# Graph-attention and slice-attention kernel: sorted rows loaded in a new layout, slice sums produced already transposed, mask bias in bf16

A Trainium2 kernel in Tile, reviewed for correctness before it was run.

## The reference

~~~python
import numpy as np
import jax
import jax.numpy as jnp
def _softmax(x, axis=-1):
    return jax.nn.softmax(x, axis=axis)
def _gelu(x):
    return jax.nn.gelu(x, approximate=True)
def _silu(x):
    return jax.nn.silu(x)
def _sigmoid(x):
    return jax.nn.sigmoid(x)
def _layernorm(x, axis=-1, eps=1e-5):
    m = jnp.mean(x, axis=axis, keepdims=True)
    v = jnp.var(x, axis=axis, keepdims=True)
    return (x - m) / jnp.sqrt(v + eps)
def _scatter_add(tgt, idx, src, axis=0):
    return tgt.at[idx].add(src)
def _segment_sum(src, seg, n):
    return jax.ops.segment_sum(src, seg, n)
kernel_name = 'mk_adj_ffn_d1_adj_256_0109b4'
def setup_inputs(seed: int = 0):
    np.random.seed(seed)
    _w = jnp.asarray
    def _rec_inputs():
        import jax
        import jax.numpy as jnp
        _gk = jax.random.key(seed)
        x = -0.0002928 + 1 * jax.random.normal(jax.random.fold_in(_gk, 1), (32, 512, 256), jnp.float32)
        _a = jax.random.bernoulli(jax.random.fold_in(_gk, 2), 0.015625, (512, 512))
        adj = _a.astype(jnp.int32)
        return x, adj
    x, adj = _rec_inputs()
    def _L0_gnn_setup():
        import jax, jax.numpy as jnp
        import numpy as np
        ALPHA = 0.2
        NEG_INF = -9000000000000000.0
        def _gat(inp, adj_mask, W, a):
            h = jnp.matmul(inp, W)
            F_ = h.shape[-1]
            f1 = jnp.matmul(h, a[:F_, 0])
            f2 = jnp.matmul(h, a[F_:, 0])
            e = jax.nn.leaky_relu(f1[:, :, None] + f2[:, None, :], ALPHA)
            if adj_mask is not None:
                e = jnp.where(adj_mask[None, :, :] > 0, e, NEG_INF)
            att = jax.nn.softmax(e, axis=2)
            h_prime = jnp.einsum('bij,bjf->bif', att, h)
            return jax.nn.elu(h_prime)
        key = jax.random.key(seed)
        ks = jax.random.split(key, 10)
        B, N, Fin, H, O = (16, 1024, 256, 512, 256)
        def xavier(k, shape):
            fan_in, fan_out = (shape[0], shape[-1])
            bound = 1.414 * np.sqrt(6.0 / (fan_in + fan_out))
            return jax.random.uniform(k, shape, jnp.float32, -bound, bound)
        return {'x': jax.random.normal(ks[0], (B, N, Fin), jnp.float32), 'adj': jax.random.randint(ks[1], (N, N), 0, 2, jnp.int32), 'mlp1_w': xavier(ks[2], (Fin, H)), 'mlp1_b': jnp.zeros((H,), jnp.float32), 'mlp2_w': xavier(ks[3], (H, O)), 'mlp2_b': jnp.zeros((O,), jnp.float32), 'W_fc': xavier(ks[4], (H, H)), 'a_fc': xavier(ks[5], (2 * H, 1)), 'W_hand': xavier(ks[6], (O, O)), 'a_hand': xavier(ks[7], (2 * O, 1))}
    _L0_gnn_all = _L0_gnn_setup()
    _L0_gnn_in = {k: v for k, v in _L0_gnn_all.items() if k in ('mlp1_w', 'mlp1_b', 'mlp2_w', 'mlp2_b', 'W_fc', 'a_fc', 'W_hand', 'a_hand', )}
    del _L0_gnn_all
    def _L0_ffn_setup():
        import jax, jax.numpy as jnp
        import numpy as np
        DIM = 256
        H = 8
        D = 64
        G = 64
        INNER = H * D
        SCALE = D ** (-0.5)
        key = jax.random.key(seed)
        ks = jax.random.split(key, 12)
        B, N = (4, 16384)
        x = jax.random.normal(ks[0], (B, N, DIM), dtype=jnp.float32)
        s = lambda fan_in: 1.0 / np.sqrt(fan_in)
        W_fx = jax.random.normal(ks[1], (DIM, INNER), dtype=jnp.float32) * s(DIM)
        b_fx = jnp.zeros((INNER,), dtype=jnp.float32)
        W_x = jax.random.normal(ks[2], (DIM, INNER), dtype=jnp.float32) * s(DIM)
        b_x = jnp.zeros((INNER,), dtype=jnp.float32)
        A = jax.random.normal(ks[3], (G, D), dtype=jnp.float32)
        Q, _ = jnp.linalg.qr(A.T)
        W_slice = Q[:, :G].astype(jnp.float32)
        b_slice = jnp.zeros((G,), dtype=jnp.float32)
        W_q = jax.random.normal(ks[4], (D, D), dtype=jnp.float32) * s(D)
        W_k = jax.random.normal(ks[5], (D, D), dtype=jnp.float32) * s(D)
        W_v = jax.random.normal(ks[6], (D, D), dtype=jnp.float32) * s(D)
        W_out = jax.random.normal(ks[7], (INNER, DIM), dtype=jnp.float32) * s(INNER)
        b_out = jnp.zeros((DIM,), dtype=jnp.float32)
        temperature = jnp.ones((1, H, 1, 1), dtype=jnp.float32) * 0.5
        return {'x': x, 'W_fx': W_fx, 'b_fx': b_fx, 'W_x': W_x, 'b_x': b_x, 'W_slice': W_slice, 'b_slice': b_slice, 'W_q': W_q, 'W_k': W_k, 'W_v': W_v, 'W_out': W_out, 'b_out': b_out, 'temperature': temperature}
    _L0_ffn_all = _L0_ffn_setup()
    _L0_ffn_in = {k: v for k, v in _L0_ffn_all.items() if k in ('W_fx', 'b_fx', 'W_x', 'b_x', 'W_slice', 'b_slice', 'W_q', 'W_k', 'W_v', 'W_out', 'b_out', 'temperature', )}
    del _L0_ffn_all
    return {
        "x": x,
        "adj": adj,
        "L0_gnn_mlp1_w": _L0_gnn_in["mlp1_w"],
        "L0_gnn_mlp1_b": _L0_gnn_in["mlp1_b"],
        "L0_gnn_mlp2_w": _L0_gnn_in["mlp2_w"],
        "L0_gnn_mlp2_b": _L0_gnn_in["mlp2_b"],
        "L0_gnn_W_fc": _L0_gnn_in["W_fc"],
        "L0_gnn_a_fc": _L0_gnn_in["a_fc"],
        "L0_gnn_W_hand": _L0_gnn_in["W_hand"],
        "L0_gnn_a_hand": _L0_gnn_in["a_hand"],
        "L0_ffn_W_fx": _L0_ffn_in["W_fx"],
        "L0_ffn_b_fx": _L0_ffn_in["b_fx"],
        "L0_ffn_W_x": _L0_ffn_in["W_x"],
        "L0_ffn_b_x": _L0_ffn_in["b_x"],
        "L0_ffn_W_slice": _L0_ffn_in["W_slice"],
        "L0_ffn_b_slice": _L0_ffn_in["b_slice"],
        "L0_ffn_W_q": _L0_ffn_in["W_q"],
        "L0_ffn_W_k": _L0_ffn_in["W_k"],
        "L0_ffn_W_v": _L0_ffn_in["W_v"],
        "L0_ffn_W_out": _L0_ffn_in["W_out"],
        "L0_ffn_b_out": _L0_ffn_in["b_out"],
        "L0_ffn_temperature": _L0_ffn_in["temperature"],
    }
def reference(x, adj, L0_gnn_mlp1_w, L0_gnn_mlp1_b, L0_gnn_mlp2_w, L0_gnn_mlp2_b, L0_gnn_W_fc, L0_gnn_a_fc, L0_gnn_W_hand, L0_gnn_a_hand, L0_ffn_W_fx, L0_ffn_b_fx, L0_ffn_W_x, L0_ffn_b_x, L0_ffn_W_slice, L0_ffn_b_slice, L0_ffn_W_q, L0_ffn_W_k, L0_ffn_W_v, L0_ffn_W_out, L0_ffn_b_out, L0_ffn_temperature):
    import jax
    import jax.numpy as jnp
    def _L0_gnn_ref(x, adj, mlp1_w, mlp1_b, mlp2_w, mlp2_b, W_fc, a_fc, W_hand, a_hand):
        import jax, jax.numpy as jnp
        import numpy as np
        ALPHA = 0.2
        NEG_INF = -9000000000000000.0
        def _gat(inp, adj_mask, W, a):
            h = jnp.matmul(inp, W)
            F_ = h.shape[-1]
            f1 = jnp.matmul(h, a[:F_, 0])
            f2 = jnp.matmul(h, a[F_:, 0])
            e = jax.nn.leaky_relu(f1[:, :, None] + f2[:, None, :], ALPHA)
            if adj_mask is not None:
                e = jnp.where(adj_mask[None, :, :] > 0, e, NEG_INF)
            att = jax.nn.softmax(e, axis=2)
            h_prime = jnp.einsum('bij,bjf->bif', att, h)
            return jax.nn.elu(h_prime)
        out = jax.nn.relu(jnp.matmul(x, mlp1_w) + mlp1_b)
        residual = out
        out = _gat(jax.nn.relu(out), None, W_fc, a_fc)
        out = jax.nn.elu(out) + residual
        out = jax.nn.relu(jnp.matmul(out, mlp2_w) + mlp2_b)
        residual = out
        out = _gat(jax.nn.relu(out), adj, W_hand, a_hand)
        out = jax.nn.elu(out) + residual
        return jax.nn.relu(out)
    def _L0_ffn_ref(x, W_fx, b_fx, W_x, b_x, W_slice, b_slice, W_q, W_k, W_v, W_out, b_out, temperature):
        import jax, jax.numpy as jnp
        import numpy as np
        DIM = 256
        H = 8
        D = 64
        G = 64
        INNER = H * D
        SCALE = D ** (-0.5)
        B, N, _ = x.shape
        fx_mid = (x @ W_fx + b_fx).reshape(B, N, H, D).transpose(0, 2, 1, 3)
        x_mid = (x @ W_x + b_x).reshape(B, N, H, D).transpose(0, 2, 1, 3)
        temp = jnp.clip(temperature, 0.1, 5.0)
        slice_weights = jax.nn.softmax((x_mid @ W_slice + b_slice) / temp, axis=-1)
        slice_norm = slice_weights.sum(axis=2)
        slice_token = jnp.einsum('bhnc,bhng->bhgc', fx_mid, slice_weights)
        slice_token = slice_token / (slice_norm[..., None] + 1e-05)
        q = slice_token @ W_q
        k = slice_token @ W_k
        v = slice_token @ W_v
        attn = jax.nn.softmax(jnp.einsum('bhgc,bhkc->bhgk', q, k) * SCALE, axis=-1)
        out_slice = jnp.einsum('bhgk,bhkc->bhgc', attn, v)
        out_x = jnp.einsum('bhgc,bhng->bhnc', out_slice, slice_weights)
        out_x = out_x.transpose(0, 2, 1, 3).reshape(B, N, INNER)
        return out_x @ W_out + b_out
    x = x + _L0_gnn_ref(_layernorm(x, axis=-1), adj, L0_gnn_mlp1_w, L0_gnn_mlp1_b, L0_gnn_mlp2_w, L0_gnn_mlp2_b, L0_gnn_W_fc, L0_gnn_a_fc, L0_gnn_W_hand, L0_gnn_a_hand)
    x = x + _L0_ffn_ref(_layernorm(x, axis=-1), L0_ffn_W_fx, L0_ffn_b_fx, L0_ffn_W_x, L0_ffn_b_x, L0_ffn_W_slice, L0_ffn_b_slice, L0_ffn_W_q, L0_ffn_W_k, L0_ffn_W_v, L0_ffn_W_out, L0_ffn_b_out, L0_ffn_temperature)
    return x
~~~

## The kernel before

This version passed the check below.

Parts that the change does not touch are left out, as marked.

~~~python
from contextlib import ExitStack
import concourse.bass as bass
import concourse.tile as tile
from concourse import mybir
from concourse._compat import with_exitstack
from concourse.bass_types import dram_disjoint_views
F32 = mybir.dt.float32
I32 = mybir.dt.int32
AF = mybir.ActivationFunctionType
OP = mybir.AluOpType
AX = mybir.AxisListType
ENGINES = ("tensor", "vector", "scalar", "gpsimd", "sync")
TURNS = {
    "load": -742.6, "norm1": -217.3, "mlp1": 743.3, "h": 847.3, "factors": 855.6, "p": 885,
    "table": 895, "pv": 910, "o1": 925, "mlp2": 936, "h2": 962, "e": 970, "p2": 590, "pv2": 1012,
    "norm2": 1050, "w": 1070, "sums": 1076, "s1T": 1084, "tokens": 1155, "att": 78.2,
    "vo": 523.7, "gg": 243.7, "out": 1168,
}
PERIOD, SPARE = 91.72, 0.01
HEAD = (
    (243, -394, 14, 0, 2, 2, 0, 38, -6, -57, -26, -306, -182, 126, -448, -107, 24, -145, -19,
     984, -3, -394, 7),
    (-86, 191, -245, 43, 3, -49, 0, 0, 187, -87, -24, 282, -45, 0, -140, -297, 924, -29, 7, 0,
     21, -410, -757),
    (0, -12, 458, 33, 0, 23, 0, -538, 0, -933, -32, 0, 724, -118, -26, -35, 487, -576, -1224,
     125, 0, -2, -1),
)
TAIL = (
    (9, -189, 0, 1, 0, 710, 0, -45, -103, -26, -185, -41, 0, 510, -99, 6, 0, -90, 581, 0, 15,
     209, 0),
    (108, -81, 0, 1, -49, 31, 0, -115, 202, -383, 0, 0, 6, 17, -64, 590, 1127, 26, -44, -68, 9,
     -11, 325),
    (207, 9, 610, 12, -3, 56, 0, 140, -80, -21, 0, -139, -238, 66, 676, 2, -3, -3, 134, 14, 0,
     68, -217),
)
SAMPLE, SETUP = 8, 15.0
FLIPPED = ("xn", "u", "e", "o2", "w", "xn2", "s1")
P, Q = 128, 32
ALPHA = 0.2
SMALL, GAP = 1e-22, 1e-30
MASKED = -4.5e16
class Recorder:
    SIGNAL = 0.06
    DRAIN = 0.17
    ISSUE, BEGIN, LAND, BEHIND = 0.45, 2.2, 0.0, 3.6
    SWITCH = 0.1
    INDEXED = 1.5
    KEPT = 1
    AHEAD = 3
    def __init__(self, nc):
        self.nc, self.ops, self.logs, self.age, self.step = nc, [], {}, -1, ""
        self.joint, self.stand = False, {}
        for engine in ENGINES:
            setattr(self, engine, _Recording(self, engine))
    def _region(self, ap):
        if ap.space == bass.MemoryType.PSUM:
            return 0, P, 1
        if ap.space == bass.MemoryType.DRAM:
            parts, first, start, rest = 1, 0, ap.offset, ap.ap
        else:
            (pitch, parts), *rest = ap.ap
            first, start = divmod(ap.offset, pitch)
        unit = 128 if ap.space == bass.MemoryType.DRAM else 64
        starts, run = [start], 1
        for step, count in rest:
            if step == 1:
                run = count
            elif step:
                starts = [s + step * i for s in starts for i in range(count)]
        bits = 0
        for s in starts:
            for w in range(s // unit, (s + run - 1) // unit + 1):
                bits |= 1 << w
        return first, first + parts, bits
    def take(self, engine, method, args, kwargs):
        outs, ins = list(args[:1]), [x for x in args[1:] if isinstance(x, bass.AP)]
        for key, x in kwargs.items():
            if isinstance(x, bass.IndirectOffsetOnAxis):
                x = x.ap
            if isinstance(x, bass.AP):
                x = self.stand.get(x.tensor.name, x)
                (outs if key in ("out", "accum_out") else ins).append(x)
        op = _Op(engine, method, args, kwargs, self.age, self.step, len(self.ops))
        op.joint = self.joint
        op.mode = (0, 0)
        if engine == "tensor" and outs[0].ap[0][1] < P:
            op.mode = (ins[0].ap[0][1], outs[0].ap[0][1])
        op.cost, op.lag = self._cost(op, outs[0], ins)
        before = {}
        for aps, writes in ((ins, False), (outs, True)):
            for ap in aps:
                if not hasattr(ap.tensor, "tag"):
                    continue
                lo, hi, bits = self._region(ap)
                log = self.logs.setdefault(ap.tensor.name, _Log(ap, self.age))
                if log not in op.logs:
                    op.logs.append(log)
# ... lines 98 to 112 left out
    def _cost(self, op, out, ins):
        def words(ap):
            return ap.size() // ap.ap[0][1]
        n = words(out)
        if op.method == "indirect_dma_start":
            side = next(ap for ap in (out, *ins) if ap.space != bass.MemoryType.DRAM)
            op.moving = 4.0 * side.size() / 262144
            return self.INDEXED, self.INDEXED
        if op.method == "dma_start":
            side = next(ap for ap in (out, *ins) if ap.space != bass.MemoryType.DRAM)
            kb = out.size() / 256
            if side.ap[0][1] <= P // 4:
                op.moving = 0.3 + max(0.0, 1.08 * (kb / 128 - 1))
            else:
# ... lines 127 to 269 left out
class _Log:
    def __init__(self, ap, age):
        tensor = ap.tensor
        self.name, self.tag, self.bufs = tensor.name, tensor.tag, tensor.tag_meta.bufs
# ... lines 274 to 317 left out
):
    B, N, D = x.shape
    HID = mlp1_w.shape[1]
    HH = HID // 2
    NT = N // P
    KD = D // P
    KH = HID // P
    HEADS = temperature.shape[1]
    G = W_slice.shape[1]
    C = W_slice.shape[0]
    INNER = HEADS * C
    NP = INNER // P
    assert G == C == 64 and HEADS * G == 512 and N == 512 and HID == 512 and D == 256
    nc = Recorder(tc.nc)
    sbuf = ctx.enter_context(tc.tile_pool(name="sbuf", bufs=1))
    psum = ctx.enter_context(tc.tile_pool(name="psum", bufs=1, space=bass.MemoryType.PSUM))
    dram = ctx.enter_context(tc.tile_pool(name="dram", bufs=1, space=bass.MemoryType.DRAM))
    def ts(i, n=P):
        return slice(i * n, (i + 1) * n)
    def new(name, shape, bufs=1, tag=None, dtype=F32):
        return sbuf.tile(list(shape), dtype, name=name, tag=tag or name, bufs=bufs)
    def mm_tile(shape):
        return psum.tile(shape, F32, tag="mm", name="mm", bufs=5)
    def tr_tile(shape):
        return psum.tile(shape, F32, tag="tr", name="tr", bufs=3)
    def sm_tile(shape):
        return tr_tile(shape)
    EDGES = (0, B - 1)
    def flip(src, dst):
        nc.vector.transpose(dst, src.rearrange("p (c i) -> p c i", i=Q))
    def by_dma(what, b):
        return what in FLIPPED and b not in EDGES
    def gather(what, stage, dst):
        blocks, width = stage.shape[1:]
        scr = dram.tile([blocks, Q, P // Q, width], F32, name="scr", tag=f"scr_{what}", bufs=2)
# ... lines 353 to 358 left out
        )
    def swapped(cols):
        return cols.rearrange("p (t a i) -> p a t i", t=NT, i=Q)
    def med(name, shape=(P, 4, 256)):
        return new(name, shape, bufs=2, tag="med")
    def row(name, shape=(P, 512), tag=None):
        return new(name, shape, bufs=2, tag=tag)
    def small(name, shape, dtype=F32):
        return new(name, shape, bufs=3, dtype=dtype)
    def bcast_dram(ap, n):
        return bass.AP(tensor=ap.tensor, offset=ap.offset, ap=[[0, P], [1, n]])
    xt = {}
# ... lines 371 to 396 left out
    def logits(a, width):
# ... lines 398 to 402 left out
        for k in range(width // P):
            for s in range(2):
                scr = row("m")
                if width == HID:
                    w_k, wa = wfc[:, k, :, :HH], wfc[:, k, s, HH : HH + 1]
                    a_s = ab[:, s, :].rearrange("p (s f) -> p s f", s=2)
                    scr_k = scr.rearrange("p (s f) -> p s f", s=2)
                else:
                    w_k, wa = wh[:, k, :D], wh[:, k, D + s : D + s + 1]
                    a_s, scr_k = ab[:, s, :D], scr[:, :D]
                nc.vector.scalar_tensor_tensor(
                    scr_k, w_k, 1.0, a_s, op0=OP.mult, op1=OP.mult, accum_out=wa
                )
    logits(a_fc, HID)
    nc.step = "setup"
    w2 = new("w2", [P, KH, D])
    nc.sync.dma_start(w2, mlp2_w.rearrange("(k p) f -> p k f", p=P))
    b2 = new("b2", [P, KD])
    nc.sync.dma_start(b2, mlp2_b.rearrange("(m p) -> p m", p=P))
    wh = new("wh", [P, KD, D + 2])
    nc.sync.dma_start(wh[:, :, :D], W_hand.rearrange("(k p) f -> p k f", p=P))
    logits(a_hand, D)
    wfx = new("wfx", [P, KD, INNER])
    nc.sync.dma_start(wfx, W_fx.rearrange("(k p) f -> p k f", p=P))
    def less_last(w, source, bias):
        last = row("m")
        nc.sync.dma_start(last, bcast_dram(source[D - 1], INNER))
        for k in range(KD):
            nc.vector.tensor_tensor(w[:, k, :], w[:, k, :], last, op=OP.subtract)
        nc.sync.dma_start(w[P - 1 : P, KD - 1, :], bias.rearrange("(p f) -> p f", p=1))
    less_last(wfx, W_fx, b_fx)
    bout = new("bout", [P, D])
    nc.sync.dma_start(bout, bcast_dram(b_out, D))
    nc.vector.tensor_scalar(bout, bout, 1.0 / HEADS, None, op0=OP.mult)
    before = new("before", [P, 2 * N - P])
    nc.gpsimd.memset(before, GAP)
# ... lines 439 to 449 left out
        out=rows, in_=rows, compare_op=OP.is_ge, fill=0.0, base=Q - 1,
        pattern=[[Q, P // Q]], channel_multiplier=-1,
    )
    tri = new("tri", [P, 2, Q])
    nc.gpsimd.memset(tri, 1.0)
    nc.gpsimd.affine_select(
        out=tri[:, 0], in_=tri[:, 0], compare_op=OP.is_ge, fill=0.0, base=0,
        pattern=[[-1, Q]], channel_multiplier=1,
    )
    nc.gpsimd.affine_select(
        out=tri[:, 1], in_=tri[:, 1], compare_op=OP.is_gt, fill=0.0, base=0,
        pattern=[[1, Q]], channel_multiplier=-1,
    )
    for r in range(1, P // Q):
        nc.sync.dma_start(tri[ts(r, Q)], tri[:Q])
    digits = new("digits", [P, 4])
    number = new("number", [P, 1], dtype=I32)
    nc.gpsimd.iota(number, pattern=[[0, 1]], base=0, channel_multiplier=1)
    left = new("left", [P, 1])
    nc.vector.tensor_copy(left, number)
    nc.vector.memset(digits, 0.0)
    for d, (unit, n) in enumerate(((Q, 4), (8, 4), (4, 2))):
        digit = digits[:, d : d + 1]
        for k in range(1, n):
            nc.vector.scalar_tensor_tensor(
                digit, left, float(k * unit), digit, op0=OP.is_ge, op1=OP.add
            )
        nc.vector.scalar_tensor_tensor(left, digit, -float(unit), left, op0=OP.mult, op1=OP.add)
    of_s, of_t = digits[:, 3:4], digits[:, 2:3]
    nc.vector.tensor_scalar(of_s, of_t, -1.0, 1.0, op0=OP.mult, op1=OP.add)
    nc.vector.tensor_scalar(left, left, digits[:, 0:1], 4.0, op0=OP.subtract, op1=OP.mult)
    nc.vector.tensor_tensor(left, left, digits[:, 1:2], op=OP.add)
    carry = new("carry", [P, 2, NT])
    for c in range(NT):
        for s, (op, of) in enumerate(((OP.is_gt, of_s), (OP.is_lt, of_t))):
            nc.vector.tensor_scalar(
                carry[:, s, c : c + 1], left, float(c), of, op0=op, op1=OP.mult
            )
    neg1 = new("neg1", [P, 1])
    nc.vector.memset(neg1, -1.0)
    mhalf = new("mhalf", [P, NT])
    nc.vector.memset(mhalf, -0.5)
    mbias = new("mbias", [P, NT, N])
    weff = new("weff", [P, KD, INNER])
    wvo = new("wvo", [P, NP, D])
    wqk = new("wqk", [P, P])
    adjt = new("adjt", [P, NT, N], tag="wT", dtype=I32)
    for t in range(NT):
        nc.sync.dma_start(
            adjt[ts(t, Q)], adj.rearrange("(a i t) j -> t i a j", t=NT, i=Q)[t]
        )
    for t in range(NT):
        nc.vector.tensor_scalar(
            mbias[:, t, :].rearrange("p (a t i) -> p a t i", t=NT, i=Q),
            adjt[:, t, :].rearrange("p (a i t) -> p a t i", t=NT, i=Q), 0.0, None, op0=OP.is_gt,
        )
        nc.vector.tensor_scalar(
            mbias[:, t, :], mbias[:, t, :], -1.0, -MASKED, op0=OP.add, op1=OP.mult
        )
    temp = new("temp", [P, HEADS])
    nc.sync.dma_start(temp, bcast_dram(temperature, HEADS))
    nc.vector.tensor_scalar(temp, temp, 0.1, 5.0, op0=OP.max, op1=OP.min)
    rtemp = new("rtemp", [P, HEADS])
    nc.vector.reciprocal(rtemp, temp)
    rtemp_b = rtemp[:, :, None].to_broadcast([P, HEADS, G])
    setup = new("setup", [P, 7, P], tag="p2T")
    free = iter(range(7))
    def twice(src):
        t = setup[:, next(free), :]
        nc.vector.memset(t, 0.0)
        for s in range(2):
            nc.sync.dma_start(t[ts(s, C), ts(s, C)], src)
        return t
    def twice_transposed(src):
        pt = tr_tile([P, P])
        nc.tensor.transpose(pt, twice(src), ident)
        tT = setup[:, next(free), :]
        nc.scalar.copy(tT, pt)
        return tT
    ws2 = twice(W_slice)
    wx = new("wx", [P, KD, INNER], tag="med", bufs=2)
    nc.sync.dma_start(wx, W_x.rearrange("(k p) f -> p k f", p=P))
    less_last(wx, W_x, b_x)
    bsl = new("bsl", [P, G])
    nc.gpsimd.memset(bsl, 0.0)
    nc.sync.dma_start(bsl[P - 1 : P], b_slice.rearrange("(p f) -> p f", p=1))
    for k in range(KD):
        pt = tr_tile([P, INNER])
        for p in range(NP):
            nc.tensor.transpose(pt[:, ts(p)], wx[:, k, ts(p)], ident)
        wxT = row("u")
        nc.scalar.copy(wxT, pt)
        pw = mm_tile([P, INNER])
        for p in range(NP):
            nc.tensor.matmul(pw[:, ts(p)], wxT[:, ts(p)], ws2, start=True, stop=True)
        weff3 = weff[:, k, :].rearrange("p (h g) -> p h g", g=G)
        pw3 = pw.rearrange("p (h g) -> p h g", g=G)
        if k < KD - 1:
            nc.vector.tensor_tensor(weff3, pw3, rtemp_b, op=OP.mult)
            continue
        nc.vector.tensor_tensor(
            weff3, pw3, bsl[:, None, :].to_broadcast([P, HEADS, G]), op=OP.add
        )
        nc.vector.tensor_tensor(weff3, weff3, rtemp_b, op=OP.mult)
    wqT = twice_transposed(W_q)
    wkT = twice_transposed(W_k)
    pw = mm_tile([P, P])
    nc.tensor.matmul(pw, wqT, wkT, start=True, stop=True)
    nc.vector.tensor_copy(wqk, pw)
    wo = new("wo", [P, NP, D], tag="med", bufs=2)
    for a in range(2):
        for s in range(2):
            nc.sync.dma_start(
                wo[ts(a, C), s::2, :],
                W_out.rearrange("(b a s c) f -> a s c b f", a=2, s=2, c=C)[a, s],
            )
    wv2T = twice_transposed(W_v)
    for p in range(NP):
        pv = mm_tile([P, D])
        nc.tensor.matmul(pv, wv2T, wo[:, p, :], start=True, stop=True)
        nc.vector.tensor_copy(wvo[:, p, :], pv)
    def layernorm(src, dst, name, width=D):
        st = small(name + "_st", [P, NT, tc.nc.vector.BN_STATS_DIM])
        mv = small(name + "_mv", [P, NT, tc.nc.vector.BN_AGGR_DIM])
        for t in range(NT):
            nc.vector.bn_stats(st[:, t, :], src[:, t, :])
        for t in range(NT):
            nc.vector.bn_aggr(mv[:, t, :], st[:, t, :])
        rstd = small(name + "_rstd", [P, NT])
        nc.gpsimd.tensor_scalar(rstd, mv[:, :, 1], 1e-5, None, op0=OP.add)
        nc.gpsimd.tensor_tensor(rstd, rstd, mhalf, op=OP.pow)
        for t in range(NT):
            nc.vector.tensor_scalar(
                dst[:, t, :width], src[:, t, :width], mv[:, t, 0:1], rstd[:, t : t + 1],
                op0=OP.subtract, op1=OP.mult,
            )
    def transpose_features(what, b, src, dst, swap):
        if by_dma(what, b):
            stage = new(what + "_stage", [P, D // Q, P], tag="stage4")
            for t in range(NT):
                flip(src[:, t, :D], stage[:, :, ts(t, Q)])
            gather(what, stage, dst)
            return
        for k in range(KD):
            pt = tr_tile([P, N])
            for t in range(NT):
                nc.tensor.transpose(pt[:, ts(t)], src[:, t, ts(k)], ident)
            if swap:
                nc.scalar.copy(dst[:, k, :].rearrange("p (a t i) -> p a t i", t=NT, i=Q), swapped(pt))
            else:
                nc.scalar.copy(dst[:, k, :], pt)
    def elu_elu(parts, m, u):
        (v0, rd0, cols0), (v1, rd1, cols1) = parts
        nc.vector.tensor_scalar(u[:, cols0], v0, rd0, None, op0=OP.mult)
        nc.scalar.activation(u[:, cols1], v1, AF.Copy, scale=rd1)
        nc.vector.tensor_scalar(m, u, 0.0, None, op0=OP.min)
        nc.scalar.activation(m, m, AF.Exp)
        nc.scalar.activation(m, m, AF.Exp, bias=neg1)
        nc.vector.scalar_tensor_tensor(u, m, -1.0, u, op0=OP.add, op1=OP.max)
    TB = 3
    def weights(ex, f2, f2m):
        nc.vector.tensor_scalar(ex[:, 0], f2, f2m, None, op0=OP.subtract)
        nc.vector.tensor_scalar(ex[:, 1], f2, f2m, ALPHA, op0=OP.subtract, op1=OP.mult)
        nc.scalar.activation(ex, ex, AF.Exp)
    def tall(name, shape):
        return new(name, shape, bufs=TB, tag="tb")
    def sorted_attention(b, h, f1, f2, f2m, beta, o0T):
        W = HID + 1
        halves = (slice(0, HH + 1), slice(HH + 1, W))
        key = small("key", [P, NT])
        nc.vector.scalar_tensor_tensor(key, f2, -1.0, f2, op0=OP.mult, op1=OP.max)
        nc.vector.scalar_tensor_tensor(key, key, SMALL, f2, op0=OP.is_ge, op1=OP.mult)
        pt = tr_tile([P, N])
        for i in range(NT):
            nc.tensor.transpose(pt[:, ts(i)], key[:, i : i + 1].to_broadcast([P, P]), ident)
        keys = row("keys", tag="m")
        nc.scalar.copy(keys, pt)
        rank, above = small("rank", [P, NT]), small("above", [P, NT])
        for t in range(NT):
            at = N - P - t * P
            nc.vector.scalar_tensor_tensor(
                row("less", tag="m"), keys, key[:, t : t + 1], before[:, at : at + N],
                op0=OP.subtract, op1=OP.is_lt, accum_out=rank[:, t : t + 1],
            )
        ranks, cuts = small("ranks", [P, NT], I32), small("cuts", [P, NT], I32)
        nc.vector.tensor_copy(ranks, rank)
        for t in range(NT):
            nc.scalar.activation(
                row("more", tag="u"), keys, AF.Sign, bias=f1[:, t : t + 1],
                accum_out=above[:, t : t + 1],
            )
        nc.vector.tensor_scalar(above, above, -0.5, N / 2.0, op0=OP.mult, op1=OP.add)
        nc.vector.tensor_scalar(cuts, above, N - 1.0, 0.0, op0=OP.min, op1=OP.max)
        low = small("low", [P, NT])
        nc.vector.tensor_scalar(low, f1, f2m, 0.0, op0=OP.add, op1=OP.max)
        nc.scalar.activation(low, low, AF.Exp, scale=-beta)
        nc.vector.memset(f1, 1.0)
        pile = dram.tile([N, W + 1], F32, name="pile", tag=f"pile{b}", bufs=1)
        for t, view in enumerate(dram_disjoint_views(pile, NT)):
            nc.stand[view.tensor.name] = pile[ts(t)]
            nc.gpsimd.indirect_dma_start(
                out=view, out_offset=bass.IndirectOffsetOnAxis(ap=ranks[:, t : t + 1], axis=0),
                in_=h[:, t].rearrange("p s f -> p (s f)"), in_offset=None,
            )
        hs = new("hs", [P, NT, W + 1], tag="h")
        for r in range(P // Q):
            nc.sync.dma_start(hs[ts(r, Q)], pile[ts(r)].rearrange("(c i) f -> i c f", i=Q))
        nc.step = "p"
        ex = small("ex", [P, 2, NT])
        weights(ex, hs[:, :, W], f2m)
        lw = new("lw", [P, 2, NT, Q])
        gw = new("gw", [P, NT, 4, 2, P // Q])
        for s in range(2):
            nc.vector.tensor_tensor(
                lw[:, s], tri[:, s, None, :].to_broadcast([P, NT, Q]),
                ex[:, s, :, None].to_broadcast([P, NT, Q]), op=OP.mult,
            )
            nc.vector.tensor_tensor(
                gw[:, :, :, s, :], rows[:, None, None, :].to_broadcast([P, NT, 4, P // Q]),
                ex[:, s, :, None, None].to_broadcast([P, NT, 4, P // Q]), op=OP.mult,
            )
        sums = tall("sums", [P, W])
        for cols in halves:
            pm = mm_tile([P, HH + 1])[:, : cols.stop - cols.start]
            nc.joint = True
            for c in range(NT):
                nc.tensor.matmul(
                    pm[ts(c, Q)], gw[:, c].rearrange("p k s r -> p (k s r)"), hs[:, c, cols],
                    start=True, stop=True,
                )
            nc.joint = False
            nc.scalar.copy(sums[:, cols], pm)
        total = dram.tile([Q, W], F32, name="total", tag=f"total{b}", bufs=1)
        for c in range(NT):
            nc.sync.dma_start(total[ts(c, 8)], sums[c * Q : c * Q + 8])
        totals = new("totals", [P, W])
        for r in range(P // Q):
            nc.sync.dma_start(totals[ts(r, Q)], total)
        nc.step = "table"
        table = dram.tile([N, 2 * W], F32, name="table", tag=f"table{b}", bufs=1)
        for cols in halves:
            for s in range(2):
                n = cols.stop - cols.start
                pms = [mm_tile([P, HH + 1])[:, :n] for r in range(P // Q)]
                nc.joint = True
                for r, pm in enumerate(pms):
                    for c in range(NT):
                        nc.tensor.matmul(
                            pm[ts(c, Q)], lw[ts(r, Q), s, c, :], hs[ts(r, Q), c, cols],
                            start=True, stop=False,
                        )
                for r, pm in enumerate(pms):
                    for c in range(NT):
                        nc.tensor.matmul(
                            pm[ts(c, Q)], carry[ts(r, Q), s, c : c + 1].to_broadcast([Q, Q]),
                            totals[ts(r, Q), cols], start=False, stop=True,
                        )
                nc.joint = False
                tb = tall("tb", [P, NT, n])
                for r, pm in enumerate(pms):
                    nc.scalar.copy(tb[:, r, :], pm)
                at = s * W + cols.start
                nc.sync.dma_start(table[:, at : at + n].rearrange("(r p) f -> p r f", p=P), tb)
        nc.step = "pv"
        o1T = new("o1T", [P, KH, N])
        stage = new("u_stage", [P, HID // Q, P], bufs=2, tag="stage")
        for i in range(NT):
            v = tall("v", [P, 2 * W])
            nc.gpsimd.indirect_dma_start(
                out=v, out_offset=None, in_=table,
                in_offset=bass.IndirectOffsetOnAxis(ap=cuts[:, i : i + 1], axis=0),
            )
            nc.vector.scalar_tensor_tensor(
                v[:, :W], v[:, W:], low[:, i : i + 1], v[:, :W], op0=OP.mult, op1=OP.add
            )
            rd = small("rd", [P, 1])
            nc.vector.reciprocal(rd, v[:, HH : HH + 1])
            u, m = row("u"), row("m")
            elu_elu([(v[:, :HH], rd, ts(0, HH)), (v[:, HH + 1 : W], rd, ts(1, HH))], m, u)
            flip(u, stage[:, :, ts(i, Q)])
        nc.step = "o1"
        gather("u", stage, o1T)
# ... lines 732 to 819 left out
    def middle(b, o1T):
# ... lines 821 to 881 left out
        gather("o2", stage, r2)
        x1 = new("x1", [P, NT, D], bufs=2)
        nc.sync.dma_start(x1, x[b].rearrange("(p t) d -> p t d", p=P))
        nc.step = "pv2"
        for i2 in range(NT // 2):
            parts = []
            for s in range(2):
                i = 2 * i2 + s
                pm = mm_tile([P, D + 1])
                for j in range(NT):
                    nc.tensor.matmul(
                        pm, pT[:, j, ts(i)], h[:, j, : D + 1], start=(j == 0), stop=(j == NT - 1)
                    )
                rd = small("rd2", [P, 1])
                nc.vector.reciprocal(rd, pm[:, D : D + 1])
                parts.append((pm[:, :D], rd, s))
            u, m = row("u2", (P, 2, D), "u"), row("m2", (P, 2, D), "m")
            elu_elu(parts, m, u)
            for s in range(2):
                u3 = u[:, s, :].rearrange("p (k a i) -> p k a i", k=KD, i=Q)
                r3 = r2[:, 2 * i2 + s, :].rearrange("p (a k i) -> p k a i", k=KD, i=Q)
                nc.vector.tensor_tensor(u3, u3, r3, op=OP.add)
            nc.vector.scalar_tensor_tensor(
                x1[:, ts(i2, 2), :], u, 0.0, x1[:, ts(i2, 2), :], op0=OP.max, op1=OP.add
            )
        return x1
    def back(b, x1):
        nc.step = "norm2"
        xn = new("xn2", [P, NT, D])
        nc.gpsimd.memset(xn[:, :, D - 1 : D], 1.0)
        layernorm(x1, xn, "ln2", D - 1)
        xnT = new("xn2T", [P, KD, N])
        if by_dma("xn2", b):
            raw = new("xn2_raw", [P, KD, N], tag="o2T")
            transpose_features("xn2", b, xn, raw, True)
            for k in range(KD):
                nc.scalar.copy(
                    xnT[:, k, :].rearrange("p (t a i) -> p t a i", t=NT, i=Q), swapped(raw[:, k, :])
                )
        else:
            transpose_features("xn2", b, xn, xnT, False)
        nc.step = "w"
        w = new("w", [P, NT, INNER], tag="o0T" if b == B - 1 else None, bufs=1 + (b == B - 1))
        wT = new("wT", [P, NP, N], tag="o1T" if b == B - 1 else None)
        if by_dma("w", b):
            stage_w = new("w_stage", [P, INNER // Q, P], bufs=2, tag="stage")
        for t in range(NT):
            pm = mm_tile([P, INNER])
            for k in range(KD):
                nc.tensor.matmul(
                    pm, xnT[:, k, ts(t)], weff[:, k, :], start=(k == 0), stop=(k == KD - 1)
                )
            wt = w[:, t, :]
            w3 = wt.rearrange("p (h g) -> p h g", g=G)
            pm3 = pm.rearrange("p (h g) -> p h g", g=G)
            mx = small("mx", [P, HEADS])
            nc.vector.tensor_reduce(mx, pm3, axis=AX.X, op=OP.max)
            nc.vector.tensor_tensor(
                w3, pm3, mx[:, :, None].to_broadcast([P, HEADS, G]), op=OP.subtract
            )
            nc.scalar.activation(wt, wt, AF.Exp)
            rs = small("rs", [P, HEADS])
            nc.vector.tensor_reduce(rs, w3, axis=AX.X, op=OP.add)
            nc.vector.reciprocal(rs, rs)
            nc.vector.tensor_tensor(
                w3, w3, rs[:, :, None].to_broadcast([P, HEADS, G]), op=OP.mult
            )
            if by_dma("w", b):
                flip(wt, stage_w[:, :, ts(t, Q)])
                continue
            pt = tr_tile([P, NP, P])
            for p in range(NP):
                nc.tensor.transpose(pt[:, p, :], w[:, t, ts(p)], ident)
            nc.scalar.copy(wT[:, :, ts(t)], pt)
        nc.step = "sums"
        s1 = new("s1", [P, NP, D])
        if by_dma("s1", b):
            stage = new("s1_stage", [P, D // Q, P], tag="stage4")
        for p in range(NP):
            pm = mm_tile([P, D])
            for t in range(NT):
                nc.tensor.matmul(
                    pm, w[:, t, ts(p)], xn[:, t, :], start=(t == 0), stop=(t == NT - 1)
                )
            rn = small("rn", [P, 1])
            nc.vector.tensor_scalar(rn, pm[:, D - 1 : D], 1e-5, None, op0=OP.add)
            nc.vector.reciprocal(rn, rn)
            nc.vector.tensor_scalar(s1[:, p, :], pm, rn, None, op0=OP.mult)
            if by_dma("s1", b):
                flip(s1[:, p, :], stage[:, :, ts(p, Q)])
        if by_dma("w", b):
            raw = new("w_raw", [P, NP, N], tag="w")
            gather("w", stage_w, raw)
            for p in range(NP):
                nc.scalar.copy(
                    wT[:, p, :].rearrange("p (t a i) -> p t a i", t=NT, i=Q), swapped(raw[:, p, :])
                )
        nc.step = "s1T"
        s1T = med("s1T", (P, KD, INNER))
        if by_dma("s1", b):
            gather("s1", stage, s1T)
        else:
            for k in range(KD):
                pt = tr_tile([P, INNER])
                for p in range(NP):
                    nc.tensor.transpose(pt[:, ts(p)], s1[:, p, ts(k)], ident)
                nc.scalar.copy(
                    s1T[:, k, :].rearrange("p (a n i) -> p a n i", n=NP, i=Q), swapped(pt)
                )
        nc.step = "tokens"
        nc.joint = True
        pm = mm_tile([P, 2, 2, G])
        for p in range(NP):
            for k in range(KD):
                for s in range(2):
                    nc.tensor.matmul(
                        pm[ts(s, C), p % 2, p // 2, :].rearrange("c (a i) -> c a i", i=Q),
                        wfx[:, k, ts(2 * p + s, C)],
                        s1T[:, k, :].rearrange("p (a n i) -> p n a i", n=NP, i=Q)[:, p, ts(s, 2)],
                        start=(k == 0), stop=(k == KD - 1),
                    )
        nc.joint = False
        tok = new("tok", [P, 2, 2, G])
        nc.vector.tensor_copy(tok, pm)
        pq = mm_tile([P, 2, 2, G])
        nc.tensor.matmul(pq, wqk, tok, start=True, stop=True)
        q = new("q", [P, 2, 2, G])
        nc.scalar.copy(q, pq)
        def quarters(dst, left, right):
            nc.joint = True
            for j in range(2):
                for r in range(2):
                    for c in range(2):
                        nc.tensor.matmul(
                            dst(r, c, j), left(r, c, j), right(r, c, j), start=True, stop=True
                        )
            nc.joint = False
        psc = [sm_tile([P, 2, G]) for s in range(2)]
        quarters(
            lambda s, a, d: psc[s][ts(a, G), d, :],
            lambda s, a, d: q[ts(s, C), a, d, :],
            lambda s, a, d: tok[ts(s, C), a, d, :],
        )
        nc.step = "att"
        amax = small("amax", [P, 2, 2])
        sc = new("sc2", [P, 2, 2, G])
        for s in range(2):
            nc.vector.tensor_reduce(amax[:, s], psc[s], axis=AX.X, op=OP.max)
            nc.vector.tensor_tensor(
                sc[:, s], psc[s], amax[:, s, :, None].to_broadcast([P, 2, G]), op=OP.subtract
            )
        nc.scalar.activation(sc, sc, AF.Exp, scale=C ** -0.5)
        ra = small("ra", [P, 2, 2])
        nc.vector.tensor_reduce(ra, sc, axis=AX.X, op=OP.add)
        nc.vector.reciprocal(ra, ra)
        nc.vector.tensor_tensor(
            sc, sc, ra[:, :, :, None].to_broadcast([P, 2, 2, G]), op=OP.mult
        )
        nc.step = "vo"
        pt = tr_tile([P, 2, P])
        for a in range(2):
            nc.tensor.transpose(pt[:, a, :], tok[:, a], ident)
        tokT = new("tokT", [P, 2, P])
        nc.scalar.copy(tokT, pt)
        pt = tr_tile([P, 2, P])
        for s in range(2):
            nc.tensor.transpose(pt[:, s, :], sc[:, s], ident)
        attT = new("attT", [P, 2, P], tag="sc2")
        nc.scalar.copy(attT, pt)
        pa = [mm_tile([P, 2, G]) for d in range(2)]
        quarters(
            lambda d, a, s: pa[d][ts(a, C), s, :],
            lambda d, a, s: tokT[ts(d, G), a, ts(s, C)],
            lambda d, a, s: attT[ts(d, G), s, ts(a, G)],
        )
        mean = new("mean", [P, 2, 2, G])
        nc.vector.tensor_copy(mean[:, 0], pa[0])
        nc.scalar.copy(mean[:, 1], pa[1])
        nc.step = "gg"
        gg = med("gg")
        pg = [mm_tile([P, 2, D]) for a in range(2)]
        quarters(
            lambda a, s, d: pg[a][ts(s, G), d, :],
            lambda a, s, d: mean[ts(a, C), d, s, :],
            lambda a, s, d: wvo[ts(a, C), 2 * d + s, :],
        )
        for a in range(2):
            nc.vector.tensor_tensor(
                gg[:, a::2, :], pg[a], bout[:, None, :].to_broadcast([P, 2, D]), op=OP.add
            )
        nc.step = "out"
        rows = out[b].rearrange("(p t) d -> p t d", p=P)
        for t2 in range(NT // 2):
            po = mm_tile([P, 2, D])
            for s in range(2):
                t = 2 * t2 + s
                for p in range(NP):
                    nc.tensor.matmul(
                        po[:, s, :], wT[:, p, ts(t)], gg[:, p, :],
# ... lines 1081 to 1098 left out
_INS = [
# ... lines 1100 to 1122 left out
_OUTS = [((32, 512, 256), "float32")]
def kernel(**inputs):
# ... lines 1125 to 1131 left out
    for name in _INS:
        a = _np.ascontiguousarray(inputs[name])
        arrays[f"in_{name}_dram"] = a
        args.append(
            nc.dram_tensor(
# ... lines 1137 to 1139 left out
    for i, (shape, dtype) in enumerate(_OUTS):
        dt = _mybir.dt.from_np(_np.dtype(dtype))
        args.append(nc.dram_tensor(f"out_{i}_dram", shape, dt, kind="ExternalOutput").ap())
# ... lines 1143 to 1148 left out
~~~

## The change

The sorted rows of the first attention are fetched with one 128-partition DMA instead of four 32-partition ones. The carry matrix is rebuilt for the new block order, and the gather indices are remapped to the table's row order. The slice sums are computed directly as `xn.T @ w`, which removes `s1` and its transpose. Their normaliser is broadcast through a small DRAM line and applied when the tokens leave PSUM. Storing `mbias` as bf16 and dropping `s1` pay for a separate `hs` buffer.

~~~diff
--- before.py
+++ after.py
@@ -5,8 +5,9 @@
 from concourse._compat import with_exitstack
 from concourse.bass_types import dram_disjoint_views
 F32 = mybir.dt.float32
 I32 = mybir.dt.int32
+BF16 = mybir.dt.bfloat16
 AF = mybir.ActivationFunctionType
 OP = mybir.AluOpType
 AX = mybir.AxisListType
 ENGINES = ("tensor", "vector", "scalar", "gpsimd", "sync")
@@ -33,9 +34,9 @@
     (207, 9, 610, 12, -3, 56, 0, 140, -80, -21, 0, -139, -238, 66, 676, 2, -3, -3, 134, 14, 0,
      68, -217),
 )
 SAMPLE, SETUP = 8, 15.0
-FLIPPED = ("xn", "u", "e", "o2", "w", "xn2", "s1")
+FLIPPED = ("xn", "u", "e", "o2", "w", "xn2")
 P, Q = 128, 32
 ALPHA = 0.2
 SMALL, GAP = 1e-22, 1e-30
 MASKED = -4.5e16
@@ -45,9 +46,9 @@
     ISSUE, BEGIN, LAND, BEHIND = 0.45, 2.2, 0.0, 3.6
     SWITCH = 0.1
     INDEXED = 1.5
     KEPT = 1
-    AHEAD = 3
+    AHEAD = 4
     def __init__(self, nc):
         self.nc, self.ops, self.logs, self.age, self.step = nc, [], {}, -1, ""
         self.joint, self.stand = False, {}
         for engine in ENGINES:
@@ -476,21 +477,23 @@
             )
         nc.vector.scalar_tensor_tensor(left, digit, -float(unit), left, op0=OP.mult, op1=OP.add)
     of_s, of_t = digits[:, 3:4], digits[:, 2:3]
     nc.vector.tensor_scalar(of_s, of_t, -1.0, 1.0, op0=OP.mult, op1=OP.add)
-    nc.vector.tensor_scalar(left, left, digits[:, 0:1], 4.0, op0=OP.subtract, op1=OP.mult)
-    nc.vector.tensor_tensor(left, left, digits[:, 1:2], op=OP.add)
+    nc.vector.tensor_tensor(left, left, digits[:, 0:1], op=OP.subtract)
+    nc.vector.scalar_tensor_tensor(
+        left, digits[:, 1:2], 4.0, left, op0=OP.mult, op1=OP.add
+    )
     carry = new("carry", [P, 2, NT])
     for c in range(NT):
         for s, (op, of) in enumerate(((OP.is_gt, of_s), (OP.is_lt, of_t))):
             nc.vector.tensor_scalar(
-                carry[:, s, c : c + 1], left, float(c), of, op0=op, op1=OP.mult
+                carry[:, s, c : c + 1], left, 4.0 * c, of, op0=op, op1=OP.mult
             )
     neg1 = new("neg1", [P, 1])
     nc.vector.memset(neg1, -1.0)
     mhalf = new("mhalf", [P, NT])
     nc.vector.memset(mhalf, -0.5)
-    mbias = new("mbias", [P, NT, N])
+    mbias = new("mbias", [P, NT, N], dtype=BF16)
     weff = new("weff", [P, KD, INNER])
     wvo = new("wvo", [P, NP, D])
     wqk = new("wqk", [P, P])
     adjt = new("adjt", [P, NT, N], tag="wT", dtype=I32)
@@ -639,8 +642,17 @@
                 accum_out=above[:, t : t + 1],
             )
         nc.vector.tensor_scalar(above, above, -0.5, N / 2.0, op0=OP.mult, op1=OP.add)
         nc.vector.tensor_scalar(cuts, above, N - 1.0, 0.0, op0=OP.min, op1=OP.max)
+        swap = small("swap", [P, 2, NT], I32)
+        nc.vector.tensor_scalar(swap[:, 0], cuts, 7, None, op0=OP.logical_shift_right)
+        nc.vector.tensor_scalar(
+            swap[:, 1], cuts, 5, 3, op0=OP.logical_shift_right, op1=OP.bitwise_and
+        )
+        nc.vector.tensor_tensor(swap[:, 0], swap[:, 1], swap[:, 0], op=OP.subtract)
+        nc.vector.scalar_tensor_tensor(
+            cuts, swap[:, 0], P - Q, cuts, op0=OP.mult, op1=OP.add
+        )
         low = small("low", [P, NT])
         nc.vector.tensor_scalar(low, f1, f2m, 0.0, op0=OP.add, op1=OP.max)
         nc.scalar.activation(low, low, AF.Exp, scale=-beta)
         nc.vector.memset(f1, 1.0)
@@ -650,11 +662,10 @@
             nc.gpsimd.indirect_dma_start(
                 out=view, out_offset=bass.IndirectOffsetOnAxis(ap=ranks[:, t : t + 1], axis=0),
                 in_=h[:, t].rearrange("p s f -> p (s f)"), in_offset=None,
             )
-        hs = new("hs", [P, NT, W + 1], tag="h")
-        for r in range(P // Q):
-            nc.sync.dma_start(hs[ts(r, Q)], pile[ts(r)].rearrange("(c i) f -> i c f", i=Q))
+        hs = new("hs", [P, NT, W + 1])
+        nc.sync.dma_start(hs, pile.rearrange("(c p) f -> p c f", p=P))
         nc.step = "p"
         ex = small("ex", [P, 2, NT])
         weights(ex, hs[:, :, W], f2m)
         lw = new("lw", [P, 2, NT, Q])
@@ -953,57 +964,55 @@
             for p in range(NP):
                 nc.tensor.transpose(pt[:, p, :], w[:, t, ts(p)], ident)
             nc.scalar.copy(wT[:, :, ts(t)], pt)
         nc.step = "sums"
-        s1 = new("s1", [P, NP, D])
-        if by_dma("s1", b):
-            stage = new("s1_stage", [P, D // Q, P], tag="stage4")
-        for p in range(NP):
-            pm = mm_tile([P, D])
+        s1T = med("s1T", (P, KD, INNER))
+        for k in reversed(range(KD)):
+            pm = mm_tile([P, INNER])
             for t in range(NT):
                 nc.tensor.matmul(
-                    pm, w[:, t, ts(p)], xn[:, t, :], start=(t == 0), stop=(t == NT - 1)
+                    pm, xn[:, t, ts(k)], w[:, t, :], start=(t == 0), stop=(t == NT - 1)
                 )
-            rn = small("rn", [P, 1])
-            nc.vector.tensor_scalar(rn, pm[:, D - 1 : D], 1e-5, None, op0=OP.add)
-            nc.vector.reciprocal(rn, rn)
-            nc.vector.tensor_scalar(s1[:, p, :], pm, rn, None, op0=OP.mult)
-            if by_dma("s1", b):
-                flip(s1[:, p, :], stage[:, :, ts(p, Q)])
+            nc.scalar.copy(s1T[:, k, :], pm)
         if by_dma("w", b):
             raw = new("w_raw", [P, NP, N], tag="w")
             gather("w", stage_w, raw)
             for p in range(NP):
                 nc.scalar.copy(
                     wT[:, p, :].rearrange("p (t a i) -> p t a i", t=NT, i=Q), swapped(raw[:, p, :])
                 )
         nc.step = "s1T"
-        s1T = med("s1T", (P, KD, INNER))
-        if by_dma("s1", b):
-            gather("s1", stage, s1T)
-        else:
-            for k in range(KD):
-                pt = tr_tile([P, INNER])
-                for p in range(NP):
-                    nc.tensor.transpose(pt[:, ts(p)], s1[:, p, ts(k)], ident)
-                nc.scalar.copy(
-                    s1T[:, k, :].rearrange("p (a n i) -> p a n i", n=NP, i=Q), swapped(pt)
-                )
+        line = dram.tile([NP, 2, G], F32, name="line", tag="line", bufs=2)
+        nc.sync.dma_start(
+            line.rearrange("(o p) s g -> o (p s g)", o=1), s1T[P - 1 : P, KD - 1, :]
+        )
+        rn = new("rn", [P, NP, G], tag="mean")
+        for s in range(2):
+            nc.sync.dma_start(
+                rn[ts(s, C)],
+                bass.AP(
+                    tensor=line.tensor, offset=line.offset + s * G,
+                    ap=[[0, C], [2 * G, NP], [1, G]],
+                ),
+            )
+        nc.vector.tensor_scalar(rn, rn, 1e-5, None, op0=OP.add)
+        nc.vector.reciprocal(rn, rn)
         nc.step = "tokens"
         nc.joint = True
         pm = mm_tile([P, 2, 2, G])
         for p in range(NP):
             for k in range(KD):
                 for s in range(2):
                     nc.tensor.matmul(
-                        pm[ts(s, C), p % 2, p // 2, :].rearrange("c (a i) -> c a i", i=Q),
-                        wfx[:, k, ts(2 * p + s, C)],
-                        s1T[:, k, :].rearrange("p (a n i) -> p n a i", n=NP, i=Q)[:, p, ts(s, 2)],
+                        pm[ts(s, C), p % 2, p // 2, :], wfx[:, k, ts(2 * p + s, C)],
+                        s1T[:, k, ts(2 * p + s, G)],
                         start=(k == 0), stop=(k == KD - 1),
                     )
         nc.joint = False
         tok = new("tok", [P, 2, 2, G])
-        nc.vector.tensor_copy(tok, pm)
+        nc.vector.tensor_tensor(
+            tok, pm, rn.rearrange("c (p d) g -> c d p g", d=2), op=OP.mult
+        )
         pq = mm_tile([P, 2, 2, G])
         nc.tensor.matmul(pq, wqk, tok, start=True, stop=True)
         q = new("q", [P, 2, 2, G])
         nc.scalar.copy(q, pq)
~~~

## The check

The check is the build for the chip, then a run in the instruction-level simulator with its race detector on. The run must end, and the outputs must be finite and agree with the reference within bounds. The ways it can end:

A. it passes
B. a data race: two accesses to the same memory (SBUF, PSUM or DRAM) that nothing orders, a PSUM bank conflict among them
C. a semaphore race: a wait that different increments can meet, or an increment or clear that is not ordered with a wait and can change what the wait sees
D. deadlock or hang: instructions wait on each other for ever, whether the build finds the cycle, the simulator stops, or the run times out
E. NaN or inf turns up in an output or on the way
F. wrong values: finite, but they differ from the reference by more than the check allows
G. a read of memory that was never written or still holds another tile's data, or an access out of bounds
H. the build refuses the kernel: no space, an operand or instruction that the hardware rules do not allow, or a check of the builder such as low-precision accumulation
I. the chip stops the program with an error

## The review, before the run

**Sorted layout.** `pile.rearrange("(c p) f -> p c f", p=P)` puts position 128c+32r+i at partition 32r+i, column c. The 32-row block (c, r) therefore has index 4c+r.

A `totals` row is 8c'+4s'+r', so the digits give d0=r, d1=c', d2=s' and a remainder `left`=r'. The new code forms `left` = 4c' + r' − r and compares it with `4.0 * c`. That is exactly 4c'+r' against 4c+r, with `is_gt` for suffixes and `is_lt` for prefixes. `tri`, `gw` and `lw` depend only on i, r and c, and stay valid.

**Index remap.** The table is still stored at row 128r+32c+i. A cut of 128a+32b+i must become 128b+32a+i. The code adds (b−a)·96, which gives that. The example 200 (a=1, b=2, i=8) becomes 296 = 256+32+8. The largest result is 511, so the gather stays in bounds. All values are far below 2^24, so int32 through the fp32 ALU is exact. Both ops of the shift-and-mask instruction are bitwise. The Python integer `P - Q` as the immediate of an arithmetic op is new style here, because neighbouring code passes floats. It is a small doubt about the builder.

**pile to hs.** Four scatters write through disjoint views, and one DMA reads the whole tile. In the recorder the read now covers all four stand-in regions, which is stricter than before. `hs` is fully written, 514 columns by 4.

**Sums.** `pm[f, (h g)]` accumulates over t with 512 fp32 columns, which is one bank. Each group closes before the next tile. The token matmul reads `s1T[:, k, ts(2 * p + s, G)]`, the same head and g as the old `(a n i)` view. In the token bank, s=0 and s=1 lie in different quadrants. Each `start` finds no open group in its own quadrants, as in the Trainium skill's "PSUM" page on zero regions.

**Normaliser.** The last feature of `xn` is 1.0, so `s1T[P - 1 : P, KD - 1, :]` is the norm in (p s g) order. The read AP, with offset `s * G` and steps 2G and 1, gives head 2p+s on partitions 64s to 64s+63. Both halves of `rn` are filled. `"c (p d) g -> c d p g"` maps p to [p%2, p//2], matching `pm`. Scaling after the linear product equals scaling before it, including the bias row. The multiply has one PSUM input and three free dimensions; three free dimensions are already used for `r3`.

**Ordering.** The hand-built AP keeps `line.tensor`, so write and read are tracked on the tile. `line` has `bufs=2`.

`rn` and `mean` share one slot. `rn` dies at `tok`, before `mean` of the same trip is written. The next `rn` waits for the `gg` matmuls. `tok` of the next trip does not need `mean` of this one, so that slot alone closes no cycle. PSUM tiles waiting behind it could only matter in a bad replay order, and `sc2`/`attT` already share a slot in the same way. `s1T` still precedes `gg` in tag `med`. `raw` still reuses the `w` slot after the sums.

**bf16 mask.** 0 and about −4.5e16 survive bf16. A score of ordinary size is still absorbed, so fully masked rows stay uniform. The consumer is not shown. A VectorE read converts the dtype, while a matmul against fp32 data could be refused.

**Space.** `hs` adds 8224 bytes per partition. `mbias` frees 4096 and `s1` frees 4096. `swap` costs 96, and the old `rn` gave back 96. The net is about +32 bytes. Sharing `rn` with `mean` suggests that space is tight.

**Recorder.** `AHEAD = 4` and the untouched turn tables change the replay order in code that is not shown. The turns look like priorities, with dependencies and slots deciding.

Least trust: SBUF headroom together with the unseen reader of `mbias`, then the replay order.

Chances: A 0.76, B 0.03, C 0.01, D 0.05, E 0.01, F 0.05, G 0.02, H 0.06, I 0.01.

Forecast: A

## The result

The version passed the check.

## An earlier try

An earlier version of this change produced NaN or inf:

~~~text
NonfiniteError: pile_306 has 33924 nan elements, 51.5625%
~~~

From that version to this one:

~~~diff
--- before.py
+++ after.py
@@ -429,19 +429,19 @@
         last = row("m")
         nc.sync.dma_start(last, bcast_dram(source[D - 1], INNER))
         for k in range(KD):
             nc.vector.tensor_tensor(w[:, k, :], w[:, k, :], last, op=OP.subtract)
         nc.sync.dma_start(w[P - 1 : P, KD - 1, :], bias.rearrange("(p f) -> p f", p=1))
     less_last(wfx, W_fx, b_fx)
     bout = new("bout", [P, D])
     nc.sync.dma_start(bout, bcast_dram(b_out, D))
     nc.vector.tensor_scalar(bout, bout, 1.0 / HEADS, None, op0=OP.mult)
-    before = new("before", [P, 2 * N - P], dtype=BF16)
+    before = new("before", [P, 2 * N - P])
     nc.gpsimd.memset(before, GAP)
     nc.gpsimd.affine_select(
         out=before, in_=before, compare_op=OP.is_gt, fill=0.0, base=N - P,
         pattern=[[-1, 2 * N - P]], channel_multiplier=1,
     )
     rows = new("rows", [P, P // Q])
     nc.gpsimd.memset(rows, 1.0)
     nc.gpsimd.affine_select(
         out=rows, in_=rows, compare_op=OP.is_ge, fill=0.0, base=0,
@@ -472,25 +472,27 @@
     for d, (unit, n) in enumerate(((Q, 4), (8, 4), (4, 2))):
         digit = digits[:, d : d + 1]
         for k in range(1, n):
             nc.vector.scalar_tensor_tensor(
                 digit, left, float(k * unit), digit, op0=OP.is_ge, op1=OP.add
             )
         nc.vector.scalar_tensor_tensor(left, digit, -float(unit), left, op0=OP.mult, op1=OP.add)
     of_s, of_t = digits[:, 3:4], digits[:, 2:3]
     nc.vector.tensor_scalar(of_s, of_t, -1.0, 1.0, op0=OP.mult, op1=OP.add)
-    nc.vector.tensor_scalar(left, left, digits[:, 0:1], 4.0, op0=OP.subtract, op1=OP.mult)
-    nc.vector.tensor_tensor(left, left, digits[:, 1:2], op=OP.add)
+    nc.vector.tensor_tensor(left, left, digits[:, 0:1], op=OP.subtract)
+    nc.vector.scalar_tensor_tensor(
+        left, digits[:, 1:2], 4.0, left, op0=OP.mult, op1=OP.add
+    )
     carry = new("carry", [P, 2, NT])
     for c in range(NT):
         for s, (op, of) in enumerate(((OP.is_gt, of_s), (OP.is_lt, of_t))):
             nc.vector.tensor_scalar(
-                carry[:, s, c : c + 1], left, float(c), of, op0=op, op1=OP.mult
+                carry[:, s, c : c + 1], left, 4.0 * c, of, op0=op, op1=OP.mult
             )
     neg1 = new("neg1", [P, 1])
     nc.vector.memset(neg1, -1.0)
     mhalf = new("mhalf", [P, NT])
     nc.vector.memset(mhalf, -0.5)
     mbias = new("mbias", [P, NT, N], dtype=BF16)
     weff = new("weff", [P, KD, INNER])
     wvo = new("wvo", [P, NP, D])
     wqk = new("wqk", [P, P])
@@ -635,32 +637,40 @@
         ranks, cuts = small("ranks", [P, NT], I32), small("cuts", [P, NT], I32)
         nc.vector.tensor_copy(ranks, rank)
         for t in range(NT):
             nc.scalar.activation(
                 row("more", tag="u"), keys, AF.Sign, bias=f1[:, t : t + 1],
                 accum_out=above[:, t : t + 1],
             )
         nc.vector.tensor_scalar(above, above, -0.5, N / 2.0, op0=OP.mult, op1=OP.add)
         nc.vector.tensor_scalar(cuts, above, N - 1.0, 0.0, op0=OP.min, op1=OP.max)
+        swap = small("swap", [P, 2, NT], I32)
+        nc.vector.tensor_scalar(swap[:, 0], cuts, 7, None, op0=OP.logical_shift_right)
+        nc.vector.tensor_scalar(
+            swap[:, 1], cuts, 5, 3, op0=OP.logical_shift_right, op1=OP.bitwise_and
+        )
+        nc.vector.tensor_tensor(swap[:, 0], swap[:, 1], swap[:, 0], op=OP.subtract)
+        nc.vector.scalar_tensor_tensor(
+            cuts, swap[:, 0], P - Q, cuts, op0=OP.mult, op1=OP.add
+        )
         low = small("low", [P, NT])
         nc.vector.tensor_scalar(low, f1, f2m, 0.0, op0=OP.add, op1=OP.max)
         nc.scalar.activation(low, low, AF.Exp, scale=-beta)
         nc.vector.memset(f1, 1.0)
         pile = dram.tile([N, W + 1], F32, name="pile", tag=f"pile{b}", bufs=1)
         for t, view in enumerate(dram_disjoint_views(pile, NT)):
             nc.stand[view.tensor.name] = pile[ts(t)]
             nc.gpsimd.indirect_dma_start(
                 out=view, out_offset=bass.IndirectOffsetOnAxis(ap=ranks[:, t : t + 1], axis=0),
                 in_=h[:, t].rearrange("p s f -> p (s f)"), in_offset=None,
             )
         hs = new("hs", [P, NT, W + 1])
-        for r in range(P // Q):
-            nc.sync.dma_start(hs[ts(r, Q)], pile[ts(r)].rearrange("(c i) f -> i c f", i=Q))
+        nc.sync.dma_start(hs, pile.rearrange("(c p) f -> p c f", p=P))
         nc.step = "p"
         ex = small("ex", [P, 2, NT])
         weights(ex, hs[:, :, W], f2m)
         lw = new("lw", [P, 2, NT, Q])
         gw = new("gw", [P, NT, 4, 2, P // Q])
         for s in range(2):
             nc.vector.tensor_tensor(
                 lw[:, s], tri[:, s, None, :].to_broadcast([P, NT, Q]),
                 ex[:, s, :, None].to_broadcast([P, NT, Q]), op=OP.mult,
@@ -969,19 +979,19 @@
             for p in range(NP):
                 nc.scalar.copy(
                     wT[:, p, :].rearrange("p (t a i) -> p t a i", t=NT, i=Q), swapped(raw[:, p, :])
                 )
         nc.step = "s1T"
         line = dram.tile([NP, 2, G], F32, name="line", tag="line", bufs=2)
         nc.sync.dma_start(
             line.rearrange("(o p) s g -> o (p s g)", o=1), s1T[P - 1 : P, KD - 1, :]
         )
-        rn = new("rn", [P, NP, G])
+        rn = new("rn", [P, NP, G], tag="mean")
         for s in range(2):
             nc.sync.dma_start(
                 rn[ts(s, C)],
                 bass.AP(
                     tensor=line.tensor, offset=line.offset + s * G,
                     ap=[[0, C], [2 * G, NP], [1, G]],
                 ),
             )
         nc.vector.tensor_scalar(rn, rn, 1e-5, None, op0=OP.add)
~~~

## Which parts matter

Each of these was run through the same check:

- the change without its part at lines 643 to 656 (from `low = small("low", [P, NT])`) of the kernel before: passed the check
- the change without its part at lines 957 to 990 (from `s1 = new("s1", [P, NP, D])`) of the kernel before: was refused by the build ("ValueError: Input dims and shape must have the same length. input_dims = [["c"], ["p", "d"], ["g"]], input_shape = [128, 1] /   line 1156, in kernel: adj_ffn_kernel(tc, *args) /   line 1108, in adj_ffn_kernel: back(b, middle(b, front(b)))")

## Why

**The reading of `pile`.** This is the place that the earlier try points to, and that try suggests what is needed there. Each scatter writes through a disjoint view, and the recorder books it under a stand-in: `nc.stand[view.tensor.name] = pile[ts(t)]`. Scatter t really lands on rows named by `ranks`, anywhere in `pile`. The old load reads `pile[ts(r)]`, which is 128 × 514 = 65,792 elements, exactly 514 of the recorder's 128-element units. Read r therefore shares bits with the stand-in of scatter r alone.

What most likely kept that safe before was the slot: `hs = new("hs", [P, NT, W + 1], tag="h")`. `hs` takes the slot named "h", and the scatters read `h[:, t]`. If `h` lives in that single slot (its creation is in lines left out), `hs` cannot be written until all four scatters have finished.

The earlier try gave `hs` its own slot and kept the four partial reads. The tool reported `pile_306 has 33924 nan elements, 51.5625%`. That is 66 rows of 514 in an access of 128 rows, close to half. It is about what would remain unwritten if two of the four scattering DMAs had run. A replay that put a read ahead of later scatters would fit this: the accesses would then be ordered, but the wrong way round, so that NaN would appear and not a race.

The final version reads everything at once: `nc.sync.dma_start(hs, pile.rearrange("(c p) f -> p c f", p=P))`. That read meets all four stand-ins, so it no longer needs the slot as a fence. The run without lines 643 to 656 restores both `tag="h"` and the partial reads, and it passed, which agrees, though `before` is fp32 in that run too.

The same step also put `before` back from bf16 to fp32 and changed the carry, the cuts and the slot of `rn`, so the causes were not separated. bf16 holds 0 and a rounded `GAP`, and tie-breaking needs a positive value below the smallest gap between unequal keys. Lost rows from wrong ranks are less likely, but not excluded.

**Block order and remap.** By the code, the block at (c, r) is 4c+r, the carry compares 4c'+r' with 4c+r, and the cuts move by (b−a)·96. These agree. The check is a weak witness here. The run without lines 643 to 656 kept the new carry over the old layout. Block r=0, c=3 should take twelve later blocks, but there it takes three (4c'+r' > 12). That run still passed. The normaliser is summed with the same wrong weights, so the result stays a weighted average, which is the likely reason that it stayed within the bounds.

**Slice sums.** `xn[:, :, D - 1 : D]` is 1.0, so row `s1T[P - 1 : P, KD - 1, :]` is the normaliser. The multiply `rn.rearrange("c (p d) g -> c d p g", d=2)` matches `pm[ts(s, C), p % 2, p // 2, :]`. Swapping `d` and `p` there would scale the tokens of p = 1 and p = 2 by another head's norm. The run without this part was refused at that rearrange, because the old `rn` is `[128, 1]`. It shows that the parts depend on each other and says nothing of the numbers.

**Slots.** `rn` and `mean` share one: `rn` is last read at `tok`, before `mean` is written in the same trip.

**Not settled.** No run is shown of: bf16 `before` with the whole read; fp32 `before` with a separate `hs` and partial reads; the remap, bf16 `mbias` or `AHEAD = 4` alone. The recorder's edge-making is in lines left out.

## On a chip

The scatter needs distinct `ranks`: the Trainium skill's page "DMA: Bandwidth & Descriptors" says that of writes with a repeated index in one DMA only one lands, and the code relies on the `GAP` tie-break for this. Nothing shown ran on a chip, so timing and the chip's own `Exp` and `Sign` results remain open.

## The review in hindsight

The forecast was right. The step closest to the deciding point was "In the recorder the read now covers all four stand-in regions, which is stricter than before." That whole read is what the earlier try lacked.

The review did not say why the stricter read was needed. It treated the separate `hs` only as a matter of space ("`hs` adds 8224 bytes per partition"). It did not ask what dropping `tag="h"` took away. The old line `hs[ts(r, Q)], pile[ts(r)]` beside `nc.stand[view.tensor.name] = pile[ts(t)]` shows that a partial read meets the stand-in of one scatter only, so the shared slot was a likely fence.

The least trust went to SBUF headroom and the reader of `mbias`, and the build accepted both. The replay order, which the earlier try points to, came next. The block-order derivation was worth doing by hand, since a run with a mismatched carry passed.

## What to carry to other kernels

When a tile gets its own slot, ask which accesses the shared slot had been ordering, and find a data dependency that replaces it. Where scattered writes are booked under stand-in regions, the reader must overlap the stand-ins of all writers or be ordered after all of them in another way, since any row may come from any of them. A pass within bounds does not prove index arithmetic when the output is a normalised average: a version with a mismatched carry passed here, so work the indices out by hand.
